# A change to a kernel

A Trainium2 kernel in raw Bass. Each change is traced through the code before it is run; then its result is given, and at the end why.

## The kernel

This version passes the check below. Parts that the changes do not touch are left out, as marked.

~~~python
from contextlib import ExitStack
import concourse.bass as bass
from concourse import mybir
ALU = mybir.AluOpType
ACT = mybir.ActivationFunctionType
AX_X = mybir.AxisListType.X
F32 = mybir.dt.float32
F32R = mybir.dt.float32r
BF16 = mybir.dt.bfloat16
I32 = mybir.dt.int32
U32 = mybir.dt.uint32
P = 128
class Chain:
    def __init__(self, eng, sem):
        self.eng, self.sem, self.n = eng, sem, 0
    def __call__(self, ins):
        ins.then_inc(self.sem, 1)
        self.n += 1
        self.eng.wait_ge(self.sem, self.n)
class Region:
    def __init__(self, nc, start):
        self.nc, self.at = nc, -(-start // 32) * 32
    def __call__(self, name, shape, dt=F32):
        t = self.nc.alloc_sbuf_tensor_at(name, shape, dt, offset=self.at)
        size = mybir.dt.size(dt)
        for n in shape[1:]:
            size *= n
        self.at += -(-size // 32) * 32
        assert self.at <= self.nc.sbuf_usable_end, (name, self.at, self.nc.sbuf_usable_end)
        return t
def ds(start, size):
    return bass.ds(start, size)
def gps_layer(nc, x, src, dst, edge_weight, gnn_W, gnn_alpha, W_qkv, R_feat, W_out, b_out,
              gate_w, gate_b, w1, b1, w2, b2, out):
    N, D = x.shape
    E = src.shape[0]
    HD, FD = R_feat.shape
    NH = D // HD
    NE, _, HID = w1.shape
    TOPK = 2
    CAP = int(1.2 * N / NE)
    EPS = 1e-5
    TP = 125
    T = N // TP
    KD = D // P
    NF = NH * FD
    assert T * TP == N and TOPK == 2
    GC, WIN = 5, 26
    GE = GC * P
    FULL = E // GE
    TAIL = E - FULL * GE
    KEYS = T * WIN
    RING = 2
    PSR = 3
    GPI = 6
    TURNS = -(-E // (GE * GPI))
    G = TURNS * GPI
    assert GPI % RING == 0 and GPI % PSR == 0 and TURNS == T + 1 and 0 < TAIL and FULL < G
    NWIN = -(-N // WIN)
    AW = NWIN * WIN + WIN
    SLOTS = 188
    SB2 = SLOTS // 2
    TRASH = (NE + 1) * SLOTS
    HT = HID // P
    CH = 4
    NCH = HT // CH
    assert SLOTS >= CAP and CH == KD
    xg_rows = nc.dram_tensor("xg_rows", (TRASH + TOPK * N, D), F32, kind="Internal").ap()
    y_rows = nc.dram_tensor("y_rows", (NE * SLOTS, D), F32, kind="Internal").ap()
    ctx = ExitStack()
    with ctx:
        def sem(name):
            return ctx.enter_context(nc.semaphore(name))
        bank = [ctx.enter_context(nc.psum_tensor(f"bank{i}", [P, 512], F32)) for i in range(8)]
        keep = Region(nc, nc.sbuf_base)
        X = keep("X", [TP, T + 1, D])
        ident = keep("ident", [P, P])
# ... lines 78 to 80 left out
        b1T = keep("b1T", [P, NE * HT])
        b2T = keep("b2T", [P, NE * KD])
# ... lines 83 to 88 left out
        eps_c = keep("eps_c", [TP, 1])
# ... lines 90 to 93 left out
        A = graph("A", [TP, T, AW])
        Wcat = graph("Wcat", [P, KD, 2 * D + NF])
# ... lines 96 to 108 left out
        KV = graph("KV", [P, 2, 260])
        shared = graph.at
        H = graph("H", [TP, T, D])
        QT = graph("QT", [P, 2, N])
        xnT = graph("xnT", [P, KD, TP])
        V = graph("V", [TP, D])
        Kf = graph("Kf", [TP, NF])
        k_min = graph("k_min", [TP, NF])
        k_exp = graph("k_exp", [TP, NF])
# ... lines 118 to 129 left out
        first = Region(nc, shared)
# ... lines 131 to 134 left out
        first = Region(nc, late)
# ... lines 136 to 161 left out
        agg_pos = second("agg_pos", [TP, D])
        agg_neg = second("agg_neg", [TP, D])
        moe = Region(nc, keep.at)
        raw = moe("raw", [P, 2 * NCH, CH, 512])
        over_ = moe.at
        xn2 = moe("xn2", [TP, T, D])
        xn2T = moe("xn2T", [P, 2, KD, TP])
# ... lines 169 to 195 left out
        slot = moe("slot", [TP, 2, T * NE])
# ... lines 197 to 201 left out
        scat_f = moe("scat_f", [TP, 2, TOPK * T])
        em = Region(nc, over_)
        xg = em("xg", [SB2, 2, D])
        xgT = em("xgT", [P, KD, SLOTS])
        yT = em("yT", [P, KD, SLOTS])
        y = em("y", [SB2, 2, D])
        hid = em("hid", [P, HT, SLOTS])
        cm = Region(nc, keep.at)
        got = cm("got", [TP, 4, TOPK, D])
        part = cm("part", [TP, 4, D])
# ... lines 212 to 220 left out
        h_out = sem("h_out"); h_ready = sem("h_ready"); v_out = sem("v_out"); v_ready = sem("v_ready")
        k_out = sem("k_out"); kmin_ready = sem("kmin_ready"); kexp_ready = sem("kexp_ready")
# ... lines 223 to 235 left out
        over_ready = sem("over_ready"); over_out = sem("over_out"); srch_step = sem("srch_step")
        mask_ready = sem("mask_ready"); rank_out = sem("rank_out"); idx_ready = sem("idx_ready")
        scattered = sem("scattered")
        raw_in = [sem(f"raw_in{i}") for i in range(2 * NCH)]
        piece_out = sem("piece_out")
        xg_in = sem("xg_in"); xgT_out = sem("xgT_out"); xgT_ready = sem("xgT_ready")
        hid_out = sem("hid_out"); gelu_done = sem("gelu_done"); yT_ready = sem("yT_ready")
        y_out = sem("y_out"); y_half = sem("y_half"); y_ready = sem("y_ready"); y_stored = sem("y_stored")
        got_in = [sem(f"got_in{i}") for i in range(4)]
        part_ready = sem("part_ready"); res_ready = sem("res_ready")
        stored = [sem(f"stored{i}") for i in range(4)]
        EDGE_STEPS, EXP_AT, GEN_STEPS, SRCH, ROUNDS = 8, 3, 8, 5, 15
        S_EDGE, S_SMALL, S_QKT, S_MAP, S_GT = 6, 8, 8, 16, 20
        N_SETUP = 24
        block = ctx.enter_context(nc.Block())
        def bc(ap, shape):
            return ap.to_broadcast(shape)
        def row3(t):
            return t[:, :].rearrange("g (c p) -> g c p", c=GC)
        @block.sync
        def _(sp):
            sp.wait_ge(rows_zeroed, 1)
            for row, vec in ((row_src, src), (row_dst, dst), (row_w, edge_weight)):
                sp.dma_start(row[0:FULL, :], vec[0:FULL * GE].rearrange("(g e) -> g e", e=GE)).then_inc(edges_in, 16)
                sp.dma_start(row[FULL:FULL + 1, 0:TAIL], vec[FULL * GE:E].rearrange("(a e) -> a e", a=1)).then_inc(edges_in, 16)
            sp.dma_start(raw_qk[:], W_qkv[:, 0:2 * D].rearrange("(k p) n -> p k n", p=P)).then_inc(qk_in, 16)
            sp.wait_ge(consts_made, 1)
            for j in range(2):
                sp.dma_start(Rbd[j * HD:(j + 1) * HD, j * FD:(j + 1) * FD], R_feat).then_inc(r_in, 16)
            sp.dma_start(X[:, 0:T, :], x.rearrange("(t p) d -> p t d", p=TP)).then_inc(x_in, 16)
            sp.dma_start(raw_g[:], gnn_W.rearrange("(k p) n -> p k n", p=P)).then_inc(g_in, 16)
            sp.dma_start(Wcat[:, :, D:2 * D], W_qkv[:, 2 * D:3 * D].rearrange("(k p) n -> p k n", p=P)).then_inc(v_in, 16)
            sp.dma_start(Wo[:], W_out.rearrange("(k p) n -> p k n", p=P)).then_inc(wo_in, 16)
            sp.dma_start(bo_all[:], b_out.partition_broadcast(TP)).then_inc(bo_in, 16)
            sp.dma_start(xg_rows[0:TRASH, :].rearrange("(b p) d -> p b d", p=SB2),
                         bc(zero_rows[:, :].unsqueeze(1), [SB2, TRASH // SB2, D])).then_inc(xg_zeroed, 16)
            sp.wait_ge(x2_ready, T)
            def load_piece(e, c):
                if c < NCH:
                    part = w1[ds(e, 1), :, c * 512:(c + 1) * 512].rearrange("e (k p) h -> p (e k) h", p=P)
                else:
                    part = w2[ds(e, 1), (c - NCH) * 512:(c - NCH + 1) * 512, :].rearrange("e (j p) d -> p (e j) d", p=P)
                sp.dma_start(raw[:, c], part).then_inc(raw_in[c], 16)
            def load_xg(e):
                sp.dma_start(xg[:], xg_rows[ds(e * SLOTS, SLOTS), :].rearrange("(c p) d -> p c d", p=SB2)).then_inc(xg_in, 16)
            for c in range(2 * NCH):
                load_piece(0, c)
            sp.wait_ge(scattered, 16 * TOPK * T)
            sp.wait_ge(xg_zeroed, 16)
            load_xg(0)
            def store_y(e):
                sp.wait_ge(y_ready, 2 * e + 4)
                sp.dma_start(y_rows[ds(e * SLOTS, SLOTS), :].rearrange("(c p) d -> p c d", p=SB2), y[:]).then_inc(y_stored, 16)
            with sp.Fori(0, NE - 1) as e:
                sp.wait_ge(xgT_out, e * 2 + 2)
                load_xg(e + 1)
                for c in range(2 * NCH):
                    if c < NCH:
                        sp.wait_ge(hid_out, e * HT + CH * (c + 1))
                    else:
                        sp.wait_ge(piece_out, e * NCH + (c - NCH + 1))
                    load_piece(e + 1, c)
                store_y(e)
            store_y(NE - 1)
            for t in range(T):
                sp.wait_ge(res_ready, t + 1)
                sp.dma_start(out[t * TP:(t + 1) * TP, :], res[:, t % 4, :]).then_inc(stored[t % 4], 16)
            for i in range(4):
                sp.wait_ge(stored[i], 16 * len(range(i, T, 4)))
        @block.gpsimd
        def _(pool):
# ... lines 307 to 338 left out
            def distances(gi, s):
                g.tensor_tensor(away[:, s], bc(iota_k[:, :].unsqueeze(1), [P, GC, KEYS]),
                                bc(col_key[:, ds(gi, 1), :].rearrange("p a c -> p (a c)").unsqueeze(2), [P, GC, KEYS]),
                                ALU.subtract).then_inc(away_ready, 1)
# ... lines 343 to 355 left out
            g.iota(trash[:], [[N, TOPK], [TP, T]], base=TRASH, channel_multiplier=1,
                   allow_small_or_imprecise_dtypes=True).then_inc(route_consts, 1)
            pool.wait_ge(idx_ready, 1)
            pool.wait_ge(xg_zeroed, 16)
            for t in range(T):
                for k in range(TOPK):
                    g.indirect_dma_start(out=xg_rows, out_offset=bass.IndirectOffsetOnAxis(ap=scat_idx[:, k * T + t:k * T + t + 1], axis=0),
                                         in_=xn2[:, t, :], in_offset=None).then_inc(scattered, 16)
            pool.wait_ge(y_stored, 16 * (NE + 1))
            for t in range(T):
                if t >= 4:
                    pool.wait_ge(res_ready, t - 3)
                for k in range(TOPK):
                    g.indirect_dma_start(out=got[:, t % 4, k, :], out_offset=None, in_=y_rows,
# ... lines 370 to 372 left out
        def _(pe):
            mm, tr = nc.tensor.matmul, nc.tensor.transpose
            def begin(k):
                if k >= 8:
                    pe.wait_ge(act_setup, k - 7)
                return bank[k % 8]
# ... lines 379 to 421 left out
            PT, PA, PB, PKV, PKS = bank[3], bank[4], bank[5], bank[6], bank[7]
            def products(ps, slot):
                for j in range(GC):
                    for part in range(2):
                        last = mm(ps[:, 0:KEYS], src_w[:, slot, j, part * P:(part + 1) * P], key1h[:, slot, j, :],
                                  start=(j == 0 and part == 0), stop=(j == GC - 1 and part == 1))
                return last
            def group(gi, s):
                pe.wait_ge(src_ready, gi + 1)
                pe.wait_ge(key_ready, gi + 1)
                products(bank[s % PSR], s % RING).then_inc(grp_out, 1)
            def tile_work(i, first):
                G_ = lambda s: group(i * GPI + s, s)
                pe.wait_ge(xn_ready, i + 1)
                for k in range(KD):
                    last = tr(PT[:, k * TP:(k + 1) * TP], xn[:, k * P:(k + 1) * P], ident[0:TP, 0:TP])
                last.then_inc(xnT_out, 1)
                G_(0)
                pe.wait_ge(xnT_ready, i + 1)
                for k in range(KD):
                    last = mm(PA[0:TP, :], xnT[:, k, :], Wcat[:, k, 0:D], start=(k == 0), stop=(k == KD - 1))
                last.then_inc(h_out, 1)
                G_(1)
                for k in range(KD):
                    last = mm(PB[0:TP, :], xnT[:, k, :], Wcat[:, k, D:2 * D], start=(k == 0), stop=(k == KD - 1))
                last.then_inc(v_out, 1)
                G_(2)
                pe.wait_ge(h_ready, i + 1)
                for k in range(KD):
                    last = mm(PA[0:TP, 0:NF], xnT[:, k, :], Wcat[:, k, 2 * D:], start=(k == 0), stop=(k == KD - 1))
                last.then_inc(k_out, 1)
                G_(3)
                pe.wait_ge(v_ready, i + 1)
                for m in range(2):
                    for k in range(KD):
                        last = mm(PB[:, m * TP:(m + 1) * TP], Mq[:, k, m * P:(m + 1) * P], xnT[:, k, :],
                                  start=(k == 0), stop=(k == KD - 1))
                last.then_inc(q_out, 1)
                G_(4)
                pe.wait_ge(kf_ready, i + 1)
                for m in range(2):
                    mm(PKV[:, m * 256:(m + 1) * 256], Kf[:, m * P:(m + 1) * P], V[:, m * 256:(m + 1) * 256],
                       start=(first and m == 0), stop=False, skip_group_check=True)
                    last = mm(PKS[:, m:m + 1], Kf[:, m * P:(m + 1) * P], ones_f[0:TP, :],
                              start=(first and m == 0), stop=False, skip_group_check=True)
                last.then_inc(kv_out, 1)
                G_(5)
            pe.nop().then_inc(grp_out, 1)
            tile_work(0, True)
            with pe.Fori(1, T) as i:
# ... lines 472 to 476 left out
            with pe.If(some):
                pe.nop().then_inc(gen_out, 1)
                with pe.Fori(0, NWIN * G) as n:
                    pe.wait_ge(gen_step, n * GEN_STEPS + 7)
                    products(bank[0], 0).then_inc(gen_out, 1)
            PZ, PN, PG, PM = bank[4], bank[5], bank[0], bank[1]
# ... lines 483 to 503 left out
            PL = bank[7]
# ... lines 505 to 522 left out
            def ranks(ps, mask):
                mm(ps[0:TP, 0:T * NE], tri_b[:], mask[:], start=True, stop=False, skip_group_check=True)
                for s in range(1, T):
                    last = mm(ps[0:TP, s * NE:T * NE], ones_b[:], mask[:, 0:(T - s) * NE], start=False,
                              stop=(s == T - 1), skip_group_check=True)
                last.then_inc(rank_out, 1)
            pe.wait_ge(mask_ready, 2)
            mm(bank[1][0:TP, 0:T * NE], ones_b[:], above[:], start=True, stop=True).then_inc(rank_out, 1)
            ranks(bank[2], tied)
            pe.wait_ge(mask_ready, 3)
            ranks(bank[3], sel)
            PH, PX, PO = (bank[0], bank[1]), (bank[2], bank[3]), bank[4:8]
            def turn_in(e):
                pe.wait_ge(xg_in, (e + 1) * 16)
                for h in range(2):
                    for k in range(2):
                        for c in range(2):
                            o = k * SLOTS + c * SB2
                            last = tr(PX[h][:, o:o + SB2], xg[:, c, (2 * h + k) * P:(2 * h + k + 1) * P], ident[0:SB2, 0:SB2])
                    last.then_inc(xgT_out, 1)
            def expert(e, last_one):
                pe.wait_ge(xgT_ready, e * 2 + 2)
                pe.wait_ge(y_ready, e * 2 + 2)
                for c in range(NCH):
                    pe.wait_ge(raw_in[c], (e + 1) * 16)
                    for q in range(CH * c, CH * c + CH):
                        pe.wait_ge(gelu_done, e * HT + (q + 1))
                        for k in range(KD):
                            last = mm(PH[q % 2][:, 0:SLOTS], raw[:, c, k, (q % CH) * P:(q % CH + 1) * P], xgT[:, k, :],
                                      start=(k == 0), stop=(k == KD - 1))
                        last.then_inc(hid_out, 1)
                for c in range(NCH, 2 * NCH):
                    pe.wait_ge(raw_in[c], (e + 1) * 16)
                    for j in range(CH):
                        q = CH * (c - NCH) + j
                        pe.wait_ge(gelu_done, e * HT + (q + 3))
                        for d in range(KD):
                            last = mm(PO[d][:, 0:SLOTS], raw[:, c, j, d * P:(d + 1) * P], hid[:, q, :],
                                      start=(q == 0), stop=(q == HT - 1))
                    last.then_inc(piece_out, 1)
                if not last_one:
                    turn_in(e + 1)
                pe.wait_ge(yT_ready, e + 1)
                for c in range(2):
                    for d in range(KD):
                        last = tr(PH[c][0:SB2, d * P:(d + 1) * P], yT[:, d, c * SB2:(c + 1) * SB2], ident[:])
                    last.then_inc(y_out, 1)
            turn_in(0)
            with pe.Fori(0, NE - 1) as e:
                expert(e, False)
            expert(NE - 1, True)
        @block.scalar
        def _(act):
            av = nc.scalar.activation
            def take(k):
                act.wait_ge(pe_setup, k + 1)
                return bank[k % 8]
            for k, col in enumerate((col_r[:], col_key[:], col_w[:, :, :, 0], col_w[:, :, :, 1], col_blk[:], col_dst[:])):
                ps = take(k)
                av(col, ps[:, 0:GC * G].rearrange("p (c g) -> p g c", c=GC), ACT.Copy).then_inc(act_setup, 1)
            ps = take(S_EDGE)
            av(first_dst[:], ps[0:1, 0:G], ACT.Copy)
# ... lines 585 to 603 left out
            PT, PA, PB, PKV, PKS = bank[3], bank[4], bank[5], bank[6], bank[7]
            def square(gi, s):
                act.wait_ge(away_ready, gi + 1)
                av(away[:, s % RING], away[:, s % RING], ACT.Square).then_inc(square_ready, 1)
            def one_hot(gi, s, free=None):
                act.wait_ge(square_ready, gi + 1)
                if free is not None:
                    act.wait_ge(grp_out, free)
                av(key1h[:, s % RING], away[:, s % RING], ACT.Relu, bias=1.0, scale=-1.0).then_inc(key_ready, 1)
            def ahead(i, s, last_turn=False):
                gi = i * GPI
                if not last_turn or s + 1 < GPI:
                    one_hot(gi + (s + 1), s + 1, gi + (s + 1))
                if not last_turn or s + 2 < GPI:
                    square(gi + (s + 2), s + 2)
            square(0, 0)
            square(1, 1)
            one_hot(0, 0)
            with act.Fori(0, T) as i:
                act.wait_ge(xnT_out, i + 1)
                av(xnT[:], PT[:, 0:KD * TP].rearrange("p (k t) -> p k t", k=KD), ACT.Copy).then_inc(xnT_ready, 1)
                ahead(i, 0)
                act.wait_ge(h_out, i + 1)
                av(H[:, ds(i, 1), :].rearrange("p a d -> p (a d)"), PA[0:TP, :], ACT.Copy).then_inc(h_ready, 1)
                ahead(i, 1)
                act.wait_ge(v_out, i + 1)
                av(V[:], PB[0:TP, :], ACT.Copy).then_inc(v_ready, 1)
                ahead(i, 2)
                act.wait_ge(kmin_ready, i + 1)
                av(k_exp[:], k_min[:], ACT.Exp).then_inc(kexp_ready, 1)
                ahead(i, 3)
                act.wait_ge(qmin_ready, i + 1)
                av(q_exp[:], q_min[:], ACT.Exp).then_inc(qexp_ready, 1)
                ahead(i, 4)
                ahead(i, 5)
            for s in range(GPI):
                ahead(TURNS - 1, s, last_turn=True)
            act.wait_ge(kv_out, T)
            for m in range(2):
                for h in range(4):
# ... lines 644 to 647 left out
            PG = bank[0]
            act.wait_ge(A_final, 1)
            act.wait_ge(qt_ready, T)
            with act.Fori(0, T) as t:
                av(Qt[:], QT[:, :, ds(t * TP, TP)], ACT.Copy).then_inc(qt_c, 1)
                av(At[:], A[:, :, ds(t * TP, TP)], ACT.Copy).then_inc(at_c, 1)
                act.wait_ge(znT_out, t + 1)
                av(znT[:], PT[:, 0:KD * TP].rearrange("p (k t) -> p k t", k=KD), ACT.Copy).then_inc(znT_ready, 1)
                av(agg_pos[:], PG[0:TP, :], ACT.Relu)
                av(agg_neg[:], PG[0:TP, :], ACT.Relu, scale=-1.0).then_inc(agg_parts, 1)
            act.wait_ge(x2_ready, T)
            av(sd[:], mv[:, 0:T, 1], ACT.Sqrt, bias=eps_c[:]).then_inc(std2_done, 1)
            for t in range(T):
                act.wait_ge(xn2T_out, t + 1)
                av(xn2T[:, t % 2], bank[3 + t % 2][:, 0:KD * TP].rearrange("p (k t) -> p k t", k=KD), ACT.Copy).then_inc(xn2T_ready, 1)
            act.wait_ge(route_step, EXP_AT)
            av(ex[:], lg[:], ACT.Exp).then_inc(exp_ready, 1)
            PH, PX = (bank[0], bank[1]), (bank[2], bank[3])
            def xg_take(e):
                for h in range(2):
                    act.wait_ge(xgT_out, e * 2 + (h + 1))
                    av(xgT[:, 2 * h:2 * h + 2, :], PX[h][:, 0:2 * SLOTS].rearrange("p (k c) -> p k c", k=2), ACT.Copy).then_inc(xgT_ready, 1)
            def expert(e, last_one):
                for q in range(HT):
                    act.wait_ge(hid_out, e * HT + (q + 1))
                    av(hid[:, q, :], PH[q % 2][:, 0:SLOTS], ACT.Gelu, bias=b1T[:, ds(e * HT + q, 1)]).then_inc(gelu_done, 1)
                if not last_one:
                    xg_take(e + 1)
                act.wait_ge(y_out, e * 2 + 1)
                act.wait_ge(y_stored, (e + 1) * 16)
                av(y[:, 0, :], PH[0][0:SB2, :], ACT.Copy).then_inc(y_ready, 1)
            act.nop().then_inc(gelu_done, 2)
            act.nop().then_inc(y_ready, 2)
            act.nop().then_inc(y_stored, 16)
            xg_take(0)
            with act.Fori(0, NE - 1) as e:
                expert(e, False)
            expert(NE - 1, True)
        @block.vector
        def _(dve):
            v = nc.vector
# ... lines 689 to 717 left out
            PT, PA, PB = bank[3], bank[4], bank[5]
            def wait_apart(sem, value):
                dve.wait_ge(sem, value)
                dve.sem_inc(waited_apart, 1)
            def sources(gi, slot):
                for j in range(GC):
                    last = v.scalar_tensor_tensor(
                        out=src_w[:, slot, j, :].rearrange("p (a k) -> p a k", a=2),
                        in0=bc(iota_r[:, :].unsqueeze(1), [P, 2, P]),
                        scalar=col_r[:, ds(gi, 1), j],
                        in1=bc(col_w[:, ds(gi, 1), j, :].rearrange("p a w -> p (a w)").unsqueeze(2), [P, 2, P]),
                        op0=ALU.is_equal, op1=ALU.mult)
                return last
            def add_group(gi, s):
                at = dve.value_load(first_dst[0:1, ds(gi, 1)], min_val=0, max_val=N - 1)
                dve.wait_ge(grp_out, gi + 2)
                dve.wait_ge(A_step, gi + 1)
                win = A[:, :, ds(at, WIN)]
                v.tensor_tensor(win, win, bank[s % PSR][0:TP, 0:KEYS].rearrange("p (b w) -> p b w", b=T), ALU.add).then_inc(A_step, 1)
            dve.wait_ge(act_setup, S_QKT)
            dve.wait_ge(edge_step, EDGE_STEPS)
            sources(0, 0).then_inc(src_ready, 1)
            dve.wait_ge(act_setup, N_SETUP)
            def norm_tile(i):
                v.tensor_scalar(xn[:], X[:, ds(i, 1), :].rearrange("p a d -> p (a d)"), mv[:, ds(i, 1), 0], rstd[:, ds(i, 1)],
                                ALU.subtract, ALU.mult).then_inc(xn_ready, 1)
            norm_tile(0)
            with dve.Fori(0, T) as i:
                for s in range(GPI):
                    sources(i * GPI + (s + 1), (s + 1) % RING).then_inc(src_ready, 1)
                    if s == 3:
                        dve.wait_ge(k_out, i + 1)
                        v.tensor_scalar(k_min[:], PA[0:TP, 0:NF], 0.0, None, ALU.min).then_inc(kmin_ready, 1)
                    if s == 4:
                        dve.wait_ge(kexp_ready, i + 1)
                        v.scalar_tensor_tensor(out=Kf[:], in0=PA[0:TP, 0:NF], scalar=0.0, in1=k_exp[:],
                                               op0=ALU.max, op1=ALU.add).then_inc(kf_ready, 1)
                        dve.wait_ge(q_out, i + 1)
                        v.tensor_scalar(q_min[:], PB[:, 0:2 * TP], 0.0, None, ALU.min).then_inc(qmin_ready, 1)
                    if s == 5:
                        dve.wait_ge(qexp_ready, i + 1)
                        v.scalar_tensor_tensor(out=QT[:, :, ds(i * TP, TP)], in0=PB[:, 0:2 * TP].rearrange("p (m t) -> p m t", m=2),
                                               scalar=0.0, in1=q_exp[:].rearrange("p (m t) -> p m t", m=2),
                                               op0=ALU.max, op1=ALU.add).then_inc(qt_ready, 1)
                        norm_tile(i + 1)
                    add_group(i * GPI + s, s)
            for s in range(GPI):
                if s + 1 < GPI:
                    sources((TURNS - 1) * GPI + s + 1, (s + 1) % RING).then_inc(src_ready, 1)
                add_group((TURNS - 1) * GPI + s, s)
            dve.wait_ge(A_step, G + 1)
# ... lines 769 to 779 left out
                        def link(ins):
                            k[0] += 1
                            ins.then_inc(gen_step, 1)
                            dve.wait_ge(gen_step, n * GEN_STEPS + k[0])
# ... lines 784 to 800 left out
            PZ, PN, PM = bank[4], bank[5], bank[1]
# ... lines 802 to 833 left out
            PL = bank[7]
            def tv(ap):
                return ap.rearrange("p (t e) -> p t e", e=NE)
# ... lines 837 to 867 left out
                def link(ins):
                    k[0] += 1
                    ins.then_inc(srch_step, 1)
                    dve.wait_ge(srch_step, n * SRCH + k[0])
# ... lines 872 to 907 left out
            st(v.tensor_tensor(scat_f[:, 0, :], sel_k[:, 1, :], trash[:], ALU.mult))
            st(v.tensor_tensor(scat_f[:, 1, :], scat_f[:, 0, :], slot_k[:], ALU.add))
            v.tensor_copy(scat_idx[:], scat_f[:, 1, :]).then_inc(idx_ready, 1)
            PH, PO = (bank[0], bank[1]), bank[4:8]
            def expert(e):
                dve.wait_ge(piece_out, e * NCH + NCH)
                for d in range(KD):
                    last = v.tensor_scalar(yT[:, d, :], PO[d][:, 0:SLOTS], b2T[:, ds(e * KD + d, 1)], None, ALU.add)
                last.then_inc(yT_ready, 1)
                dve.wait_ge(y_out, e * 2 + 2)
                dve.wait_ge(y_stored, (e + 1) * 16)
                v.tensor_copy(y[:, 1, :], PH[1][0:SB2, :]).then_inc(y_ready, 1)
            with dve.Fori(0, NE) as e:
                expert(e)
            for t in range(T):
                dve.wait_ge(got_in[t % 4], 32 * (t // 4 + 1))
                if t >= 4:
# ... lines 925 to 928 left out
                v.scalar_tensor_tensor(out=res[:, t % 4, :], in0=got[:, t % 4, 1, :], scalar=comb_w[:, T + t:T + t + 1],
                                       in1=part[:, t % 4, :], op0=ALU.mult, op1=ALU.add).then_inc(res_ready, 1)
_INS = ['x', 'src', 'dst', 'edge_weight', 'L0_gnn_W', 'L0_gnn_alpha', 'L0_mix_W_qkv', 'L0_mix_random_matrix',
        'L0_mix_W_out', 'L0_mix_b_out', 'L0_ffn_gate_w', 'L0_ffn_gate_b', 'L0_ffn_w1', 'L0_ffn_b1', 'L0_ffn_w2',
        'L0_ffn_b2']
_OUTS = [((1250, 512), 'float32')]
def kernel(**inputs):
# ... lines 936 to 941 left out
    for name in _INS:
# ... lines 943 to 946 left out
        args.append(nc.dram_tensor(f"in_{name}_dram", a.shape, _mybir.dt.from_np(a.dtype), kind="ExternalInput").ap())
    for i, (shape, dtype) in enumerate(_OUTS):
        dt = _mybir.dt.from_np(_np.dtype(dtype))
        args.append(nc.dram_tensor(f"out_{i}_dram", shape, dt, kind="ExternalOutput").ap())
# ... lines 951 to 955 left out
~~~

## The check

Each version is built for the chip and then run in the instruction-level simulator with its race detector on. The run must end, and the outputs must be finite and agree with the reference within bounds. A version can fail by a data race, a semaphore race, a deadlock, NaN or inf, wrong values, a read of memory that it has not written, or a refusal by the build. The simulator fills memory that was never written with NaN and refuses most reads of bytes that still belong to an earlier tile.

## Change 1, to the kernel above

~~~diff
--- before.py
+++ after.py
@@ -64,6 +64,9 @@
     HT = HID // P
     CH = 4
     NCH = HT // CH
+    NP = 2 * NCH
+    WR = 4
+    LEAD = WR - 1
     assert SLOTS >= CAP and CH == KD
     xg_rows = nc.dram_tensor("xg_rows", (TRASH + TOPK * N, D), F32, kind="Internal").ap()
     y_rows = nc.dram_tensor("y_rows", (NE * SLOTS, D), F32, kind="Internal").ap()
@@ -162,7 +165,8 @@
         agg_pos = second("agg_pos", [TP, D])
         agg_neg = second("agg_neg", [TP, D])
         moe = Region(nc, keep.at)
-        raw = moe("raw", [P, 2 * NCH, CH, 512])
+        raw = moe("raw", [P, WR, CH, 512])
+        parts = moe("parts", [P, WR, 2, CH, 512], F32R)
         over_ = moe.at
         xn2 = moe("xn2", [TP, T, D])
         xn2T = moe("xn2T", [P, 2, KD, TP])
@@ -202,10 +206,14 @@
         scat_f = moe("scat_f", [TP, 2, TOPK * T])
         em = Region(nc, over_)
         xg = em("xg", [SB2, 2, D])
-        xgT = em("xgT", [P, KD, SLOTS])
+        xgT = em("xgT", [P, KD, 2 * SLOTS], F32R)
         yT = em("yT", [P, KD, SLOTS])
+        y_cross = em("y_cross", [P, KD, SLOTS])
         y = em("y", [SB2, 2, D])
-        hid = em("hid", [P, HT, SLOTS])
+        hid = em("hid", [P, HT, 2 * SLOTS], F32R)
+        cross = em("cross", [P, 4, SLOTS])
+        pre = em("pre", [P, 4, SLOTS])
+        gel = em("gel", [P, 4, SLOTS])
         cm = Region(nc, keep.at)
         got = cm("got", [TP, 4, TOPK, D])
         part = cm("part", [TP, 4, D])
@@ -236,11 +244,12 @@
         over_ready = sem("over_ready"); over_out = sem("over_out"); srch_step = sem("srch_step")
         mask_ready = sem("mask_ready"); rank_out = sem("rank_out"); idx_ready = sem("idx_ready")
         scattered = sem("scattered")
-        raw_in = [sem(f"raw_in{i}") for i in range(2 * NCH)]
-        piece_out = sem("piece_out")
-        xg_in = sem("xg_in"); xgT_out = sem("xgT_out"); xgT_ready = sem("xgT_ready")
-        hid_out = sem("hid_out"); gelu_done = sem("gelu_done"); yT_ready = sem("yT_ready")
-        y_out = sem("y_out"); y_half = sem("y_half"); y_ready = sem("y_ready"); y_stored = sem("y_stored")
+        raw_in = [sem(f"raw_in{i}") for i in range(WR)]
+        w_hi_ready = sem("w_hi_ready"); w_lo_ready = sem("w_lo_ready"); w_end_ready = sem("w_end_ready"); piece_out = sem("piece_out")
+        xg_in = sem("xg_in"); xgT_out = sem("xgT_out"); x_hi_ready = sem("x_hi_ready"); x_lo_ready = sem("x_lo_ready")
+        hid_out = sem("hid_out"); cross_ready = sem("cross_ready"); pre_ready = sem("pre_ready"); hid_hi_ready = sem("hid_hi_ready")
+        hid_lo_ready = sem("hid_lo_ready"); gelu_done = sem("gelu_done"); y_cross_ready = sem("y_cross_ready"); yT_ready = sem("yT_ready")
+        y_out = sem("y_out"); y_ready = sem("y_ready"); y_stored = sem("y_stored")
         got_in = [sem(f"got_in{i}") for i in range(4)]
         part_ready = sem("part_ready"); res_ready = sem("res_ready")
         stored = [sem(f"stored{i}") for i in range(4)]
@@ -275,27 +284,37 @@
                     part = w1[ds(e, 1), :, c * 512:(c + 1) * 512].rearrange("e (k p) h -> p (e k) h", p=P)
                 else:
                     part = w2[ds(e, 1), (c - NCH) * 512:(c - NCH + 1) * 512, :].rearrange("e (j p) d -> p (e j) d", p=P)
-                sp.dma_start(raw[:, c], part).then_inc(raw_in[c], 16)
+                sp.dma_start(raw[:, c % WR], part).then_inc(raw_in[c % WR], 16)
             def load_xg(e):
                 sp.dma_start(xg[:], xg_rows[ds(e * SLOTS, SLOTS), :].rearrange("(c p) d -> p c d", p=SB2)).then_inc(xg_in, 16)
-            for c in range(2 * NCH):
+            def store_y(e):
+                sp.wait_ge(y_ready, 2 * e + 4)
+                sp.dma_start(y_rows[ds(e * SLOTS, SLOTS), :].rearrange("(c p) d -> p c d", p=SB2), y[:]).then_inc(y_stored, 16)
+            def expert(e, first, last_one):
+                if not last_one:
+                    sp.wait_ge(xgT_out, e * 2 + 2)
+                    load_xg(e + 1)
+                for c in range(NP):
+                    ahead = c + LEAD + WR
+                    if not last_one or ahead < NP:
+                        sp.wait_ge(w_lo_ready, e * NP + (c + LEAD + 1))
+                        sp.wait_ge(w_end_ready, e * NP + (c + LEAD + 1))
+                        load_piece(e + ahead // NP, ahead % NP)
+                    if c == 1 and not first:
+                        store_y(e - 1)
+            for c in range(WR):
                 load_piece(0, c)
+            for c in range(LEAD):
+                sp.wait_ge(w_lo_ready, c + 1)
+                sp.wait_ge(w_end_ready, c + 1)
+                load_piece(0, WR + c)
             sp.wait_ge(scattered, 16 * TOPK * T)
             sp.wait_ge(xg_zeroed, 16)
             load_xg(0)
-            def store_y(e):
-                sp.wait_ge(y_ready, 2 * e + 4)
-                sp.dma_start(y_rows[ds(e * SLOTS, SLOTS), :].rearrange("(c p) d -> p c d", p=SB2), y[:]).then_inc(y_stored, 16)
-            with sp.Fori(0, NE - 1) as e:
-                sp.wait_ge(xgT_out, e * 2 + 2)
-                load_xg(e + 1)
-                for c in range(2 * NCH):
-                    if c < NCH:
-                        sp.wait_ge(hid_out, e * HT + CH * (c + 1))
-                    else:
-                        sp.wait_ge(piece_out, e * NCH + (c - NCH + 1))
-                    load_piece(e + 1, c)
-                store_y(e)
+            expert(0, True, False)
+            with sp.Fori(1, NE - 1) as e:
+                expert(e, False, False)
+            expert(NE - 1, False, True)
             store_y(NE - 1)
             for t in range(T):
                 sp.wait_ge(res_ready, t + 1)
@@ -361,6 +380,11 @@
                 for k in range(TOPK):
                     g.indirect_dma_start(out=xg_rows, out_offset=bass.IndirectOffsetOnAxis(ap=scat_idx[:, k * T + t:k * T + t + 1], axis=0),
                                          in_=xn2[:, t, :], in_offset=None).then_inc(scattered, 16)
+            with pool.Fori(0, NE * NP // WR) as n:
+                for c in range(WR):
+                    pool.wait_ge(w_hi_ready, (n * WR + (c + 1)) * CH)
+                    g.tensor_tensor(parts[:, c, 1, CH - 1, :], raw[:, c, CH - 1, :], parts[:, c, 0, CH - 1, :].bitcast(F32),
+                                    ALU.subtract).then_inc(w_end_ready, 1)
             pool.wait_ge(y_stored, 16 * (NE + 1))
             for t in range(T):
                 if t >= 4:
@@ -438,26 +462,28 @@
                 last.then_inc(xnT_out, 1)
                 G_(0)
                 pe.wait_ge(xnT_ready, i + 1)
-                for k in range(KD):
-                    last = mm(PA[0:TP, :], xnT[:, k, :], Wcat[:, k, 0:D], start=(k == 0), stop=(k == KD - 1))
-                last.then_inc(h_out, 1)
+                def project(ps, cols, ks):
+                    for k in ks:
+                        last = mm(ps, xnT[:, k, :], Wcat[:, k, cols], start=(k == 0), stop=(k == KD - 1))
+                    return last
+                project(PA[0:TP, :], slice(0, D), (0, 1))
                 G_(1)
-                for k in range(KD):
-                    last = mm(PB[0:TP, :], xnT[:, k, :], Wcat[:, k, D:2 * D], start=(k == 0), stop=(k == KD - 1))
-                last.then_inc(v_out, 1)
+                project(PA[0:TP, :], slice(0, D), (2, 3)).then_inc(h_out, 1)
+                project(PB[0:TP, :], slice(D, 2 * D), (0,))
                 G_(2)
+                project(PB[0:TP, :], slice(D, 2 * D), (1, 2))
+                G_(3)
+                project(PB[0:TP, :], slice(D, 2 * D), (3,)).then_inc(v_out, 1)
                 pe.wait_ge(h_ready, i + 1)
-                for k in range(KD):
-                    last = mm(PA[0:TP, 0:NF], xnT[:, k, :], Wcat[:, k, 2 * D:], start=(k == 0), stop=(k == KD - 1))
-                last.then_inc(k_out, 1)
-                G_(3)
+                project(PA[0:TP, 0:NF], slice(2 * D, 2 * D + NF), range(KD)).then_inc(k_out, 1)
+                G_(4)
                 pe.wait_ge(v_ready, i + 1)
                 for m in range(2):
                     for k in range(KD):
                         last = mm(PB[:, m * TP:(m + 1) * TP], Mq[:, k, m * P:(m + 1) * P], xnT[:, k, :],
                                   start=(k == 0), stop=(k == KD - 1))
                 last.then_inc(q_out, 1)
-                G_(4)
+                G_(5)
                 pe.wait_ge(kf_ready, i + 1)
                 for m in range(2):
                     mm(PKV[:, m * 256:(m + 1) * 256], Kf[:, m * P:(m + 1) * P], V[:, m * 256:(m + 1) * 256],
@@ -465,7 +491,6 @@
                     last = mm(PKS[:, m:m + 1], Kf[:, m * P:(m + 1) * P], ones_f[0:TP, :],
                               start=(first and m == 0), stop=False, skip_group_check=True)
                 last.then_inc(kv_out, 1)
-                G_(5)
             pe.nop().then_inc(grp_out, 1)
             tile_work(0, True)
             with pe.Fori(1, T) as i:
@@ -532,45 +557,58 @@
             pe.wait_ge(mask_ready, 3)
             ranks(bank[3], sel)
             PH, PX, PO = (bank[0], bank[1]), (bank[2], bank[3]), bank[4:8]
+            WIDE = max(SLOTS, 256)
             def turn_in(e):
                 pe.wait_ge(xg_in, (e + 1) * 16)
+                pe.wait_ge(y_ready, e * 2 + 2)
                 for h in range(2):
                     for k in range(2):
                         for c in range(2):
                             o = k * SLOTS + c * SB2
                             last = tr(PX[h][:, o:o + SB2], xg[:, c, (2 * h + k) * P:(2 * h + k + 1) * P], ident[0:SB2, 0:SB2])
                     last.then_inc(xgT_out, 1)
-            def expert(e, last_one):
-                pe.wait_ge(xgT_ready, e * 2 + 2)
-                pe.wait_ge(y_ready, e * 2 + 2)
-                for c in range(NCH):
-                    pe.wait_ge(raw_in[c], (e + 1) * 16)
-                    for q in range(CH * c, CH * c + CH):
-                        pe.wait_ge(gelu_done, e * HT + (q + 1))
-                        for k in range(KD):
-                            last = mm(PH[q % 2][:, 0:SLOTS], raw[:, c, k, (q % CH) * P:(q % CH + 1) * P], xgT[:, k, :],
-                                      start=(k == 0), stop=(k == KD - 1))
-                        last.then_inc(hid_out, 1)
-                for c in range(NCH, 2 * NCH):
-                    pe.wait_ge(raw_in[c], (e + 1) * 16)
-                    for j in range(CH):
-                        q = CH * (c - NCH) + j
-                        pe.wait_ge(gelu_done, e * HT + (q + 3))
-                        for d in range(KD):
-                            last = mm(PO[d][:, 0:SLOTS], raw[:, c, j, d * P:(d + 1) * P], hid[:, q, :],
-                                      start=(q == 0), stop=(q == HT - 1))
-                    last.then_inc(piece_out, 1)
-                if not last_one:
-                    turn_in(e + 1)
+            def turn_out(e):
                 pe.wait_ge(yT_ready, e + 1)
                 for c in range(2):
                     for d in range(KD):
-                        last = tr(PH[c][0:SB2, d * P:(d + 1) * P], yT[:, d, c * SB2:(c + 1) * SB2], ident[:])
+                        last = tr(PX[c][0:SB2, d * P:(d + 1) * P], yT[:, d, c * SB2:(c + 1) * SB2], ident[:])
                     last.then_inc(y_out, 1)
+            def split_product(ps, slot, row, col, moving, start, stop):
+                cols = slice(col * P, (col + 1) * P)
+                mm(ps[:, 0:2 * SLOTS], parts[:, slot, 0, row, cols], moving, start=start, stop=False, skip_group_check=True)
+                return mm(ps[:, 0:WIDE], parts[:, slot, 1, row, cols], moving[:, 0:WIDE], start=False, stop=stop,
+                          skip_group_check=True)
+            def expert(e, first, last_one):
+                for c in range(NP):
+                    pe.wait_ge(w_lo_ready, e * NP + (c + 1))
+                    pe.wait_ge(w_end_ready, e * NP + (c + 1))
+                    if c == 0:
+                        pe.wait_ge(x_hi_ready, e * 2 + 2)
+                        pe.wait_ge(x_lo_ready, e * 2 + 2)
+                    if c == NP - 1 and not last_one:
+                        turn_in(e + 1)
+                    for j in range(CH):
+                        if c < NCH:
+                            q = CH * c + j
+                            pe.wait_ge(pre_ready, e * HT + (q + 1))
+                            for k in range(KD):
+                                last = split_product(PH[q % 2], c % WR, k, j, xgT[:, k, :], k == 0, k == KD - 1)
+                            last.then_inc(hid_out, 1)
+                        else:
+                            q = CH * (c - NCH) + j
+                            if q % 2 == 0:
+                                pe.wait_ge(hid_lo_ready, e * (HT // 2) + (q // 2 + 1))
+                            for d in range(KD):
+                                last = split_product(PO[d], c % WR, j, d, hid[:, q, :], q == 0, q == HT - 1)
+                    pe.nop().then_inc(piece_out, 1)
+                    if c == 0 and not first:
+                        turn_out(e - 1)
             turn_in(0)
-            with pe.Fori(0, NE - 1) as e:
-                expert(e, False)
-            expert(NE - 1, True)
+            expert(0, True, False)
+            with pe.Fori(1, NE - 1) as e:
+                expert(e, False, False)
+            expert(NE - 1, False, True)
+            turn_out(NE - 1)
         @block.scalar
         def _(act):
             av = nc.scalar.activation
@@ -616,6 +654,7 @@
                     one_hot(gi + (s + 1), s + 1, gi + (s + 1))
                 if not last_turn or s + 2 < GPI:
                     square(gi + (s + 2), s + 2)
+            av(k_exp[:, 0:1], eps_c[:], ACT.Exp)
             square(0, 0)
             square(1, 1)
             one_hot(0, 0)
@@ -623,18 +662,18 @@
                 act.wait_ge(xnT_out, i + 1)
                 av(xnT[:], PT[:, 0:KD * TP].rearrange("p (k t) -> p k t", k=KD), ACT.Copy).then_inc(xnT_ready, 1)
                 ahead(i, 0)
+                ahead(i, 1)
                 act.wait_ge(h_out, i + 1)
                 av(H[:, ds(i, 1), :].rearrange("p a d -> p (a d)"), PA[0:TP, :], ACT.Copy).then_inc(h_ready, 1)
-                ahead(i, 1)
+                ahead(i, 2)
+                ahead(i, 3)
                 act.wait_ge(v_out, i + 1)
                 av(V[:], PB[0:TP, :], ACT.Copy).then_inc(v_ready, 1)
-                ahead(i, 2)
                 act.wait_ge(kmin_ready, i + 1)
                 av(k_exp[:], k_min[:], ACT.Exp).then_inc(kexp_ready, 1)
-                ahead(i, 3)
+                ahead(i, 4)
                 act.wait_ge(qmin_ready, i + 1)
                 av(q_exp[:], q_min[:], ACT.Exp).then_inc(qexp_ready, 1)
-                ahead(i, 4)
                 ahead(i, 5)
             for s in range(GPI):
                 ahead(TURNS - 1, s, last_turn=True)
@@ -662,27 +701,60 @@
                 av(xn2T[:, t % 2], bank[3 + t % 2][:, 0:KD * TP].rearrange("p (k t) -> p k t", k=KD), ACT.Copy).then_inc(xn2T_ready, 1)
             act.wait_ge(route_step, EXP_AT)
             av(ex[:], lg[:], ACT.Exp).then_inc(exp_ready, 1)
-            PH, PX = (bank[0], bank[1]), (bank[2], bank[3])
-            def xg_take(e):
+            PH, PX, PO = (bank[0], bank[1]), (bank[2], bank[3]), bank[4:8]
+            def split_hi(e, c, j):
+                if j == 0:
+                    act.wait_ge(raw_in[c % WR], (e * (NP // WR) + (c // WR + 1)) * 16)
+                    act.wait_ge(piece_out, e * NP + (c + 1))
+                av(parts[:, c % WR, 0, j, :], raw[:, c % WR, j, :], ACT.Copy).then_inc(w_hi_ready, 1)
+            def x_hi(e):
                 for h in range(2):
                     act.wait_ge(xgT_out, e * 2 + (h + 1))
-                    av(xgT[:, 2 * h:2 * h + 2, :], PX[h][:, 0:2 * SLOTS].rearrange("p (k c) -> p k c", k=2), ACT.Copy).then_inc(xgT_ready, 1)
-            def expert(e, last_one):
-                for q in range(HT):
-                    act.wait_ge(hid_out, e * HT + (q + 1))
-                    av(hid[:, q, :], PH[q % 2][:, 0:SLOTS], ACT.Gelu, bias=b1T[:, ds(e * HT + q, 1)]).then_inc(gelu_done, 1)
-                if not last_one:
-                    xg_take(e + 1)
+                    av(xgT[:, 2 * h:2 * h + 2, 0:SLOTS], PX[h][:, 0:2 * SLOTS].rearrange("p (k c) -> p k c", k=2), ACT.Copy).then_inc(x_hi_ready, 1)
+            def cross_y(e):
+                act.wait_ge(piece_out, e * NP + (NP + WR))
+                for d in range(KD):
+                    av(y_cross[:, d, :], PO[d][:, SLOTS:2 * SLOTS], ACT.Identity, bias=b2T[:, ds(e * KD + d, 1)]).then_inc(y_cross_ready, 1)
+            def take_y(e):
                 act.wait_ge(y_out, e * 2 + 1)
                 act.wait_ge(y_stored, (e + 1) * 16)
-                av(y[:, 0, :], PH[0][0:SB2, :], ACT.Copy).then_inc(y_ready, 1)
-            act.nop().then_inc(gelu_done, 2)
+                av(y[:, 0, :], PX[0][0:SB2, :], ACT.Copy).then_inc(y_ready, 1)
+            def expert(e, first, last_one):
+                if not first:
+                    cross_y(e - 1)
+                for c in range(NP):
+                    for j in range(CH):
+                        q = CH * c + j
+                        if c < NCH:
+                            act.wait_ge(hid_out, e * HT + (q + 1))
+                            av(cross[:, q % 4, :], PH[q % 2][:, SLOTS:2 * SLOTS], ACT.Identity,
+                               bias=b1T[:, ds(e * HT + q, 1)]).then_inc(cross_ready, 1)
+                        if not last_one or c + LEAD < NP:
+                            split_hi(e + (c + LEAD) // NP, (c + LEAD) % NP, j)
+                        if c < NCH and j % 2 == 1:
+                            two = slice(q % 4 - 1, q % 4 + 1)
+                            act.wait_ge(pre_ready, e * HT + (q + 3))
+                            av(gel[:, two, :], pre[:, two, :], ACT.Gelu).then_inc(gelu_done, 1)
+                            act.wait_ge(gelu_done, e * (HT // 2) + (q // 2 + 1))
+                            av(hid[:, q - 1:q + 1, 0:SLOTS], gel[:, two, :], ACT.Copy).then_inc(hid_hi_ready, 1)
+                    if c == 1 and not first:
+                        take_y(e - 1)
+                    if c == NP - 1 and not last_one:
+                        x_hi(e + 1)
+            act.nop().then_inc(pre_ready, 2)
             act.nop().then_inc(y_ready, 2)
             act.nop().then_inc(y_stored, 16)
-            xg_take(0)
-            with act.Fori(0, NE - 1) as e:
-                expert(e, False)
-            expert(NE - 1, True)
+            act.nop().then_inc(piece_out, WR)
+            for c in range(LEAD):
+                for j in range(CH):
+                    split_hi(0, c, j)
+            x_hi(0)
+            expert(0, True, False)
+            with act.Fori(1, NE - 1) as e:
+                expert(e, False, False)
+            expert(NE - 1, False, True)
+            cross_y(NE - 1)
+            take_y(NE - 1)
         @block.vector
         def _(dve):
             v = nc.vector
@@ -744,22 +816,22 @@
             norm_tile(0)
             with dve.Fori(0, T) as i:
                 for s in range(GPI):
-                    sources(i * GPI + (s + 1), (s + 1) % RING).then_inc(src_ready, 1)
-                    if s == 3:
-                        dve.wait_ge(k_out, i + 1)
-                        v.tensor_scalar(k_min[:], PA[0:TP, 0:NF], 0.0, None, ALU.min).then_inc(kmin_ready, 1)
-                    if s == 4:
+                    if s == 5:
                         dve.wait_ge(kexp_ready, i + 1)
                         v.scalar_tensor_tensor(out=Kf[:], in0=PA[0:TP, 0:NF], scalar=0.0, in1=k_exp[:],
                                                op0=ALU.max, op1=ALU.add).then_inc(kf_ready, 1)
+                    sources(i * GPI + (s + 1), (s + 1) % RING).then_inc(src_ready, 1)
+                    if s == 4:
+                        dve.wait_ge(k_out, i + 1)
+                        v.tensor_scalar(k_min[:], PA[0:TP, 0:NF], 0.0, None, ALU.min).then_inc(kmin_ready, 1)
+                    if s == 5:
                         dve.wait_ge(q_out, i + 1)
                         v.tensor_scalar(q_min[:], PB[:, 0:2 * TP], 0.0, None, ALU.min).then_inc(qmin_ready, 1)
-                    if s == 5:
+                        norm_tile(i + 1)
                         dve.wait_ge(qexp_ready, i + 1)
                         v.scalar_tensor_tensor(out=QT[:, :, ds(i * TP, TP)], in0=PB[:, 0:2 * TP].rearrange("p (m t) -> p m t", m=2),
                                                scalar=0.0, in1=q_exp[:].rearrange("p (m t) -> p m t", m=2),
                                                op0=ALU.max, op1=ALU.add).then_inc(qt_ready, 1)
-                        norm_tile(i + 1)
                     add_group(i * GPI + s, s)
             for s in range(GPI):
                 if s + 1 < GPI:
@@ -908,17 +980,62 @@
             st(v.tensor_tensor(scat_f[:, 0, :], sel_k[:, 1, :], trash[:], ALU.mult))
             st(v.tensor_tensor(scat_f[:, 1, :], scat_f[:, 0, :], slot_k[:], ALU.add))
             v.tensor_copy(scat_idx[:], scat_f[:, 1, :]).then_inc(idx_ready, 1)
-            PH, PO = (bank[0], bank[1]), bank[4:8]
-            def expert(e):
-                dve.wait_ge(piece_out, e * NCH + NCH)
+            PH, PX, PO = (bank[0], bank[1]), (bank[2], bank[3]), bank[4:8]
+            def split_lo(e, c, j):
+                if j < CH - 1:
+                    dve.wait_ge(w_hi_ready, (e * NP + c) * CH + (j + 1))
+                    low = v.tensor_tensor(parts[:, c % WR, 1, j, :], raw[:, c % WR, j, :], parts[:, c % WR, 0, j, :].bitcast(F32), ALU.subtract)
+                    if j == CH - 2:
+                        low.then_inc(w_lo_ready, 1)
+            def x_lo(e):
+                for h in range(2):
+                    dve.wait_ge(x_hi_ready, e * 2 + (h + 1))
+                    k = slice(2 * h, 2 * h + 2)
+                    v.tensor_tensor(xgT[:, k, SLOTS:], PX[h][:, 0:2 * SLOTS].rearrange("p (k c) -> p k c", k=2),
+                                    xgT[:, k, 0:SLOTS].bitcast(F32), ALU.subtract).then_inc(x_lo_ready, 1)
+            def hid_lo(e, q):
+                dve.wait_ge(hid_hi_ready, e * (HT // 2) + (q // 2 + 1))
+                v.tensor_tensor(hid[:, q:q + 2, SLOTS:], gel[:, q % 4:q % 4 + 2, :], hid[:, q:q + 2, 0:SLOTS].bitcast(F32),
+                                ALU.subtract).then_inc(hid_lo_ready, 1)
+            def add_y(e):
+                dve.wait_ge(piece_out, e * NP + (NP + WR))
                 for d in range(KD):
-                    last = v.tensor_scalar(yT[:, d, :], PO[d][:, 0:SLOTS], b2T[:, ds(e * KD + d, 1)], None, ALU.add)
+                    dve.wait_ge(y_cross_ready, e * KD + (d + 1))
+                    last = v.tensor_tensor(yT[:, d, :], PO[d][:, 0:SLOTS], y_cross[:, d, :], ALU.add)
                 last.then_inc(yT_ready, 1)
+            def take_y(e):
                 dve.wait_ge(y_out, e * 2 + 2)
                 dve.wait_ge(y_stored, (e + 1) * 16)
-                v.tensor_copy(y[:, 1, :], PH[1][0:SB2, :]).then_inc(y_ready, 1)
-            with dve.Fori(0, NE) as e:
-                expert(e)
+                v.tensor_copy(y[:, 1, :], PX[1][0:SB2, :]).then_inc(y_ready, 1)
+            def expert(e, first, last_one):
+                if not first:
+                    add_y(e - 1)
+                for c in range(NP):
+                    for j in range(CH):
+                        q = CH * c + j
+                        if c < NCH:
+                            dve.wait_ge(cross_ready, e * HT + (q + 1))
+                            v.tensor_tensor(pre[:, q % 4, :], PH[q % 2][:, 0:SLOTS], cross[:, q % 4, :], ALU.add).then_inc(pre_ready, 1)
+                        if not last_one or c + LEAD < NP:
+                            split_lo(e + (c + LEAD) // NP, (c + LEAD) % NP, j)
+                        if c < NCH and j % 2 == 0 and q > 0:
+                            hid_lo(e, q - 2)
+                        if c == NCH and j == 0:
+                            hid_lo(e, HT - 2)
+                    if c == 1 and not first:
+                        take_y(e - 1)
+                    if c == NP - 1 and not last_one:
+                        x_lo(e + 1)
+            for c in range(LEAD):
+                for j in range(CH):
+                    split_lo(0, c, j)
+            x_lo(0)
+            expert(0, True, False)
+            with dve.Fori(1, NE - 1) as e:
+                expert(e, False, False)
+            expert(NE - 1, False, True)
+            add_y(NE - 1)
+            take_y(NE - 1)
             for t in range(T):
                 dve.wait_ge(got_in[t % 4], 32 * (t // 4 + 1))
                 if t >= 4:
~~~

### Trace

1. The diff, hunk by hunk.
- Constants: NP = 2·NCH, WR = 4, LEAD = 3.
- SBUF: `raw` shrinks to WR slots. `parts` (F32R hi/lo), `y_cross`, `cross`, `pre` and `gel` are new. `xgT` and `hid` double in width and become F32R.
- Semaphores: `raw_in` shrinks to 4. New are `w_hi_ready`, `w_lo_ready`, `w_end_ready`, `x_hi_ready`, `x_lo_ready`, `cross_ready`, `pre_ready`, `hid_hi_ready`, `hid_lo_ready` and `y_cross_ready`. `y_half` and `xgT_ready` go.
- SP: a rotating weight loader, with `store_y(e - 1)` delayed into expert e.
- Pool: a loop writing row CH-1 of the low parts.
- PE graph part: projections are spread among groups. ACT and DVE are reordered to match.
- PE expert: split products, `turn_in` gains a `y_ready` wait, `turn_out(e - 1)` moves into expert e.
- ACT and DVE experts: splits, cross terms, and `take_y(e - 1)` after piece 1 of expert e.

2. Sizes. CAP ≤ SLOTS = 188 with N = 1250 fits NE = 8. HID is not printed; HT = 16, NCH = 4, NP = 8 is used for illustration. `raw` is 32768 bytes and `parts` 65536, where the old `raw` was 65536. The `em` set is about 53 KiB. The keep total is partly left out, so the sum cannot be formed exactly, though the visible parts stay well below the limit.

3. Graph part. Does the rearranged order of `PA`, `PB` and the ring still hold? PE holds `h_out` until after G_(1); ACT does `ahead(i, 0)` and `ahead(i, 1)` before waiting on it. G_(2) needs `key_ready` of group 2, made by `ahead(i, 1)`. G_(3) needs group 3 from `ahead(i, 2)`, after the H copy, whose `h_out` PE issues before G_(2). G_(4) needs `ahead(i, 3)`, which ACT does before `v_out`. G_(5) needs `ahead(i, 4)`, after k_exp. That needs `kmin_ready`, made by DVE at s == 4 after `k_out`, which PE increments before G_(4). The chain makes progress.

4. DVE at s == 5. `Kf` now comes before `sources(...)`. Its `kexp_ready` depends on `kmin_ready` from s == 4, already issued. `q_out` precedes G_(5) on PE, and `q_exp` follows `ahead(i, 4)`, whose one_hot 5 needs `grp_out` of group 3 and a square already queued. `add_group` at s == 5 needs G_(5), whose source was written at s == 4. This closes. The added `av(k_exp[:, 0:1], eps_c[:], ACT.Exp)` writes a scratch cell before use; the writer of `eps_c` is in left-out lines.

5. Weight ring. Piece g = e·NP + c uses slot g % 4. ACT waits `raw_in` at (g // 4 + 1)·16 and `piece_out` at g + 1, with 4 preloaded by `act.nop().then_inc(piece_out, WR)`. For g = 0 the value 1 is met. For g = 4 the value 5 needs piece 0 past. A middle g = 11 needs 12, that is, pieces 0 to 7. SP reloads g + 4 after `w_lo_ready` and `w_end_ready` reach g + 1; rows 0 to 2 pass through DVE and row 3 through Pool, so all four high copies are behind those waits. For the last expert only c = 0 satisfies `ahead < NP` and loads piece 7. The counts agree.

6. `pe.nop().then_inc(piece_out, 1)` replaces `last.then_inc(piece_out, 1)`. The Trainium skill's PSUM page states that an increment on a trailing nop is not a completion signal, because the sequencer waits only for dispatch. ACT's `split_hi` overwrites `parts` on this count, and `cross_y`/`add_y` read PO on it. If the builder's nop is that sequencer instruction, the first crossing, piece 0 against g = 4, is open to a data race. Whether `pe.nop()` becomes an engine-level nop is not shown, so this remains a possible fault.

7. Split product. The first matmul with start covers columns 0:376, clearing the bank's bits and writing those columns. The second adds to 0:256. Columns 188:256 receive extra low·low terms, which belong to the true product. One output needs 376 ≤ 512 columns. Value is sound.

8. Hidden chain. PE waits `pre_ready` at q + 1 with 2 preloaded, so bank `PH[q % 2]` is free after q - 2. ACT's Gelu at odd q waits q + 3, meaning q + 1 `pre` results, which includes q. `hid_lo(e, q - 2)` on DVE comes at even q, after `pre` of q; PE for q = 2 needs only `pre` 0. No cycle here.

9. Can the new wait in `turn_in` be met? The line is `pe.wait_ge(y_ready, e * 2 + 2)`. Increments to `y_ready` are `act.nop().then_inc(y_ready, 2)`, one from ACT's `take_y` and one from DVE's `take_y` per expert. After the preload and k experts taken, the value is 2 + 2k. `turn_in(0)` wants 2, which is met. In `expert(0, True, False)` at `c == NP - 1`, PE calls `turn_in(1)`, which wants 4, so `take_y(0)` must have run on both engines.

10. Where does `take_y(0)` run? On ACT and DVE it is `if c == 1 and not first: take_y(e - 1)`, so in expert 1. It waits on `y_out`, which PE raises in `turn_out(0)`, called `if c == 0 and not first` in PE's expert 1. PE reaches expert 1 only after `turn_in(1)` and the rest of piece 7. PE therefore waits for its own later work.

11. Could another engine get round it? ACT in expert 0 ends with `x_hi(1)`, waiting `xgT_out` 3, raised only by the blocked `turn_in(1)`; value stays 2. DVE stops in `x_lo(1)` on `x_hi_ready` 3. ACT and DVE do not reach `cross_y(0)` or `add_y(0)`, so `yT_ready` stays 0. SP stalls too, on the weight lead or on `xgT_out` 4. The old `expert(e)` waited the same value, but there `turn_out`-style transposes and `take_y` of expert e - 1 had already been issued inside expert e - 1, so 4 was reachable. Now the take lags by one expert while the value does not. No printed line adds to `y_ready` otherwise, and the left-out lines lie in other stages. The stop occurs on every schedule.

12. Remaining: Pool reads only SBUF and waits `w_hi_ready` at (g + 1)·CH. `got` lands over `raw` only after the final `y_stored` count. Neither adds a certain fault.

13. Weighing. The self-wait at `turn_in(1)` is certain: it needs `y_ready` 4 while only 2 can exist. The nop increment is a possible race that would be met earlier, but it rests on how the nop is treated. The forecast is that PE, ACT, DVE and SP come to rest near the end of expert 0 and the run never ends.

Verdict before the run: it deadlocks (chance of passing: 3 in 100).

### Result

The version failed with a data race.

~~~text
RaceCondition: Single-core race (core 0)
WRITE(parts_130) without proper synchronization with prior op READ(parts_130) which is PE instruction #1531, but this WRITE is only synchronized with PE instructions through #1530.
Prior Instruction I-1453 :  PE Matmult wait:S[hid_lo_ready]>=1 out=[dt.float32@bank4_set:[[512, 128], [1, 376]]] in=[dt.float32r@hid_170_set:[[6016, 128], [1, 376]], dt.float32r@parts_130_set:[[16384, 128], [1, 128]]] start_tensor_calc=True stop_tensor_calc=False tile_size=(128, 128) tile_position=(0, 0) 
Current Instruction I-2677 : ACT Activation wait:S[piece_out]>=9 out=[dt.float32r@parts_130_set:[[16384, 128], [1, 512]]] in=[dt.float32@raw_129_set:[[8192, 128], [1, 512]], 0, 1, 0] func=ActivationFunctionType.Copy  update:S[w_hi_ready]++1
Prior Instruction Traceback:
  File 
~~~

## Trying a fix

Step 6 found it: the write waits `piece_out` 9, counting preload 4 and pieces 0 to 4; the read is piece 4's first `PO` matmul. Earlier pieces are covered by `hid_out`, so only `PO` pieces need completion increments. Steps 9 to 11's late `y_ready` wait is mended too.

~~~diff
--- before.py
+++ after.py
@@ -561,5 +561,4 @@
             def turn_in(e):
                 pe.wait_ge(xg_in, (e + 1) * 16)
-                pe.wait_ge(y_ready, e * 2 + 2)
                 for h in range(2):
                     for k in range(2):
@@ -587,4 +586,5 @@
                         pe.wait_ge(x_lo_ready, e * 2 + 2)
                     if c == NP - 1 and not last_one:
+                        pe.wait_ge(y_ready, e * 2 + 2)
                         turn_in(e + 1)
                     for j in range(CH):
@@ -601,5 +601,8 @@
                             for d in range(KD):
                                 last = split_product(PO[d], c % WR, j, d, hid[:, q, :], q == 0, q == HT - 1)
-                    pe.nop().then_inc(piece_out, 1)
+                    if c < NCH:
+                        pe.nop().then_inc(piece_out, 1)
+                    else:
+                        last.then_inc(piece_out, 1)
                     if c == 0 and not first:
                         turn_out(e - 1)
~~~

Each `PO` piece now signals from its last matmul, so `parts`, `hid` and `PO` are released on completion, and every count stays. Before `turn_in(e + 1)` the wait is `e * 2 + 2`, which `take_y(e - 1)` can supply: 2 in expert 0, 4 in expert 1. Remaining risks are the mixed nop and matmul increments, the larger `em` region over left-out tiles, and numerical bounds. Passing is likelier than not. Chance of passing: 77 in 100.

The patched version passed the check.

The pass bears out that no second fault shows once all three hunks are in; it does not prove the two `y_ready` hunks alone, and the patched version was not run on a chip. The patch cures the race and gives up nothing of the change. The nops kept below `NCH` rest on ACT's `hid_out` waits. A nop of the next expert does not fill the count that `cross_y` and `add_y` wait for: it follows PE's `pre_ready` wait for q = 2, which needs that expert's `pre` of q = 0, and ACT and DVE pass their waits before that. In expert 0 the `y_ready` value 2 is the preload by `act.nop().then_inc(y_ready, 2)`; `take_y(e - 1)` supplies its part only from expert 1 on. Using `e * 2` inside `turn_in` would also mend that wait.

## Why change 1 failed

The rule is on the Trainium skill's PSUM page: an increment on a sequencer nop can fire while an earlier matmul is in flight, so it belongs on the producing instruction. Before the change `last.then_inc(piece_out, 1)` put it on each w2 piece's last matmul. By that page a chip may likewise let ACT overwrite weights before a queued matmul reads them.

The trace in hindsight. Step 13 ranked wrongly, because step 6 left the rule open: "Whether `pe.nop()` becomes an engine-level nop is not shown". The page it cited names nop a sequencer instruction.

Step 6 also picked the wrong crossing. For g = 4 ACT has already waited `hid_out` for q = 4, issued after piece 0's matmuls; the first unprotected one is g = 8 against piece 4. ACT reaches it at c = 5 of expert 0 and up to there needs nothing from `turn_in(1)` at c = 7, so the self-wait cannot keep the race from being met.

The self-wait of steps 9 to 11 follows from the code, but the first run stopped at the race and the patched version mends both, so no run showed the deadlock.

Step 2's "about 53 KiB" is 53312 bytes, about 52 KiB.

To carry over. When a completion count sits on a trailing nop with no wait or explicit drain before it that covers the work, treat it as no completion signal, and for each buffer reuse check whether an increment on an engine instruction covers the reader. Place a race and a deadlock in program order before ranking them.
